# A change to a kernel

A Trainium2 kernel in raw Bass. Each change is traced through the code before it is run; then its result is given, and at the end why.

## The inputs

From the reference program:

~~~python
kernel_name = 'mk_seq_preln_d1_jaxref_r8_4cb5c0'
_drawn_inputs = setup_inputs
def setup_inputs(seed: int=0):
    np.random.seed(seed)
    _w = jnp.asarray
    def _L0_attn_setup():
        import jax, jax.numpy as jnp
        import numpy as np
        HEADS = 16
        DIM_HEAD = 64
        EPS = 1e-08
        key = jax.random.key(seed)
        ks = jax.random.split(key, 5)
        B, N, D = (2, 256, 128)
        inner = HEADS * DIM_HEAD
        return {'x': jax.random.normal(ks[0], (B, N, D), jnp.float32), 'Wq': jax.random.normal(ks[1], (D, inner), jnp.float32) * D ** (-0.5), 'Wkv': jax.random.normal(ks[2], (D, 2 * inner), jnp.float32) * D ** (-0.5), 'Wo': jax.random.normal(ks[3], (inner, D), jnp.float32) * inner ** (-0.5), 'bo': jax.random.normal(ks[4], (D,), jnp.float32) * 0.02}
    _L0_attn_in = _L0_attn_setup()
    def _L0_ffn_setup():
        import jax, jax.numpy as jnp
        import numpy as np
        E, H, I = (8, 128, 64)
        NG, TKG, TOPK = (4, 2, 4)
        SCALE = 2.5
        def _mlp(x, wg, wu, wd):
            return jax.nn.silu(x @ wg) * (x @ wu) @ wd
        key = jax.random.key(seed)
        ks = jax.random.split(key, 8)
        s = 0.02
        return {'hidden_states': jax.random.normal(ks[0], (32, 32, H), jnp.float32), 'gate_w': jax.random.normal(ks[1], (E, H), jnp.float32) * np.float32(np.sqrt(2.0 / H)), 'correction_bias': jnp.zeros((E,), jnp.float32), 'Wg': jax.random.normal(ks[2], (E, H, I), jnp.float32) * s, 'Wu': jax.random.normal(ks[3], (E, H, I), jnp.float32) * s, 'Wd': jax.random.normal(ks[4], (E, I, H), jnp.float32) * s, 'Wg_s': jax.random.normal(ks[5], (H, I), jnp.float32) * s, 'Wu_s': jax.random.normal(ks[6], (H, I), jnp.float32) * s, 'Wd_s': jax.random.normal(ks[7], (I, H), jnp.float32) * s}
    _L0_ffn_in = _L0_ffn_setup()
    _d = {'L0_attn_x': _L0_attn_in['x'], 'L0_attn_Wq': _L0_attn_in['Wq'], 'L0_attn_Wkv': _L0_attn_in['Wkv'], 'L0_attn_Wo': _L0_attn_in['Wo'], 'L0_attn_bo': _L0_attn_in['bo'], 'L0_ffn_gate_w': _L0_ffn_in['gate_w'], 'L0_ffn_correction_bias': _L0_ffn_in['correction_bias'], 'L0_ffn_Wg': _L0_ffn_in['Wg'], 'L0_ffn_Wu': _L0_ffn_in['Wu'], 'L0_ffn_Wd': _L0_ffn_in['Wd'], 'L0_ffn_Wg_s': _L0_ffn_in['Wg_s'], 'L0_ffn_Wu_s': _L0_ffn_in['Wu_s'], 'L0_ffn_Wd_s': _L0_ffn_in['Wd_s']}
    _x0 = _d['L0_attn_x']
    _d['L0_attn_x'] = jax.random.normal(jax.random.fold_in(jax.random.key(seed), 1), (4, 1024, 128), dtype=_x0.dtype)
    del _x0
    return _d
def setup_inputs(seed=0):
    import zlib
    import numpy as np
    out = dict(_drawn_inputs(seed))
    spreads = {'L0_ffn_correction_bias': (0.0, 0.8)}
    factors = {'L0_attn_bo': 2.799,
     'L0_ffn_gate_w': 8.0,
     'L0_ffn_Wg': 8.0,
     'L0_ffn_Wu': 8.0,
     'L0_ffn_Wd': 8.0,
     'L0_ffn_Wg_s': 8.0,
     'L0_ffn_Wu_s': 8.0,
     'L0_ffn_Wd_s': 8.0}
    for name, (base, spread) in spreads.items():
        noise = np.random.default_rng([zlib.crc32(name.encode()), seed]).standard_normal(out[name].shape)
        drawn = base * np.exp(spread * noise) if base else spread * noise
        out[name] = jnp.asarray(drawn.astype(out[name].dtype))
    for name, factor in factors.items():
        out[name] = (out[name] * factor).astype(out[name].dtype)
    return out
~~~

## The kernel

This version passes the check below. Parts that the changes do not touch are left out, as marked.

~~~python
from contextlib import ExitStack
import concourse.bass as bass
from concourse import mybir
from concourse.alu_op_type import AluOpType as ALU
F32 = mybir.dt.float32
F32R = mybir.dt.float32r
ACT = mybir.ActivationFunctionType
AX = mybir.AxisListType
P = 128
BANK = 512
LN_EPS = 1e-5
DEN_EPS = 1e-8
TOPK_EPS = 1e-20
ROUTED_SCALE = 2.5
TOPK, TOP_GROUPS = 4, 2
STEPS = 16
P_SLOTS = 8
PT_SLOTS = 4
LAG_T = 5
LAG_PV = 7
SHARED = {1: ("project", 0), 2: ("q", 0), 4: ("q", 1), 6: ("k", 0), 8: ("k", 1),
          10: ("project", 1), 12: ("v", 0), 14: ("v", 1)}
FILL = {("q", 0): 0, ("q", 1): 1, ("k", 0): 2, ("k", 1): 3, ("v", 0): 4, ("v", 1): 5}
FILLS = len(FILL)
SPLITS = 4
def groups_before(step):
    return sum(1 if s // 2 < 4 else 2 for s in range(step))
GROUPS = groups_before(STEPS)
def at_least(eng, sem, value):
    if isinstance(value, int) and value <= 0:
        return
    eng.wait_ge(sem, value)
def build(nc, x, Wq, Wkv, Wo, bo, gate_wT, bias, Wg, Wu, Wd, Wg_s, Wu_s, Wd_s, out):
    B, N, D = x.shape
    INNER = Wq.shape[1]
    DH = 64
    HP = INNER // P
    PAIRS = B * HP
    TB = N // P
    TILES = B * TB
    E, _, I = Wg.shape
    EI = E * I
    KD = EI // P
    NG = 4
    GS = E // NG
    QSCALE = float(DH) ** -0.5
    HALF = N // 2
    GT = HALF // P
# ... lines 49 to 51 left out
    STACK_DMAS = 12
# ... lines 53 to 55 left out
    with ctx:
        def sb(name, shape, dt=F32):
            return ctx.enter_context(nc.sbuf_tensor(name, shape, dt))
        def pb(name, shape):
            return ctx.enter_context(nc.psum_tensor(name, shape, F32))
        def sem(name):
            return ctx.enter_context(nc.semaphore(name))
        ident = sb("ident", [P, P])
# ... lines 64 to 73 left out
        stream = sb("stream", [P, TILES, D])
        xT = sb("xT", [P, B * N])
        stats = sb("stats", [P, TILES, 6])
# ... lines 77 to 104 left out
        actT = [probs[4 + i][:, 0:(KD + 1) * P] for i in range(2)]
        result = [xcur[i][:, 0:GT * D] for i in range(2)]
# ... lines 107 to 119 left out
        t_ps = [pb(f"t_ps{i}", [P, BANK]) for i in range(2)]
        o_ps = pb("o_ps", [P, BANK])
        m_ps = pb("m_ps", [P, BANK])
        sh_ps = [o_ps, m_ps]
# ... lines 124 to 153 left out
        f_T = sem("f_T")
        f_T_taken = sem("f_T_taken")
        f_logits = sem("f_logits")
        f_scores = sem("f_scores")
# ... lines 158 to 160 left out
        f_up = sem("f_up")
        f_sig = sem("f_sig")
        f_sigw = sem("f_sigw")
        f_silu = sem("f_silu")
        f_act = sem("f_act")
        f_actT = sem("f_actT")
        f_actT_taken = sem("f_actT_taken")
        f_down = sem("f_down")
        f_result = sem("f_result")
        stored = sem("stored")
        block = ctx.enter_context(nc.Block())
        CONST_LOADS = 10
        LOADS = 4
        def half(c):
            return slice(c * HALF, (c + 1) * HALF)
        def tile_cols(t):
            return slice(t * P, (t + 1) * P)
        def all_pairs(eng, pair):
            pair(0, 0, True, False, True)
            with eng.Fori(0, (PAIRS - 2) // 2) as i:
                pair(i * 2 + 1, 1, True, True, True)
                pair(i * 2 + 2, 0, True, True, True)
            pair(PAIRS - 1, 1, True, True, False)
            pair(PAIRS, 0, False, True, False)
        def all_groups(eng, group):
            groups = TILES // GT
            group(-1, 1, False, False, True)
            group(0, 0, True, False, True)
            group(1, 1, True, True, True)
            with eng.Fori(0, (groups - 4) // 2) as i:
                group(i * 2 + 2, 0, True, True, True)
                group(i * 2 + 3, 1, True, True, True)
            group(groups - 2, 0, True, True, True)
            group(groups - 1, 1, True, True, False)
            group(groups, 0, False, True, False)
        def lagging(n, s, lag, cur, prev):
            u = s - lag
            if u >= 0:
                return (n, u, 0) if cur else None
            return (n - 1, u + STEPS, 1) if prev else None
        @block.sync
        def _(sp):
            for b in range(B):
                sp.dma_start(stream[:, b * TB:(b + 1) * TB, :],
                             x_t[:, b * TB:(b + 1) * TB, :]).then_inc(x_loaded[b], 16)
            sp.dma_start(bo_all[:], bo.partition_broadcast(P)).then_inc(w_loaded, 16)
            sp.dma_start(bias_all[:], bias.partition_broadcast(P)).then_inc(w_loaded, 16)
            sp.dma_start(wo[:], Wo_t).then_inc(w_loaded, 16)
            sp.dma_start(wgate[:], gate_wT).then_inc(w_loaded, 16)
            sp.dma_start(wg[:].rearrange("h (e i) -> h e i", e=E),
                         Wg.rearrange("e h i -> h e i")).then_inc(w_loaded, 16)
            sp.dma_start(wu[:].rearrange("h (e i) -> h e i", e=E),
                         Wu.rearrange("e h i -> h e i")).then_inc(w_loaded, 16)
            sp.dma_start(wshared[:, 0:I], Wg_s).then_inc(w_loaded, 16)
            sp.dma_start(wshared[:, I:2 * I], Wu_s).then_inc(w_loaded, 16)
            sp.dma_start(wd[:, 0:KD, :], Wd_t).then_inc(w_loaded, 16)
            sp.dma_start(wd[0:I, KD, :], Wd_s).then_inc(w_loaded, 16)
            def load(parity, c, token):
                sp.dma_start(wcur[parity][:, 0, :], Wq[:, bass.ds(c, P)]).then_inc(pair_loaded[parity], 16)
                sp.dma_start(wcur[parity][:, 1, :], Wkv[:, bass.ds(c, P)]).then_inc(pair_loaded[parity], 16)
                sp.dma_start(wcur[parity][:, 2, :],
                             Wkv[:, INNER:2 * INNER][:, bass.ds(c, P)]).then_inc(pair_loaded[parity], 16)
                sp.dma_start(xcur[parity][:], xT[:, bass.ds(token, N)]).then_inc(pair_loaded[parity], 16)
            def place(m):
                if isinstance(m, int):
                    return m % HP * P, m // HP * N
                return (m & (HP - 1)) * P, ((m >> 3) & (B - 1)) * N
            def stack_q(m, parity):
                for rows, part in ((0, q_high), (DH, q_low)):
                    for h in range(2):
                        sp.dma_start(q_stack[parity][rows:rows + DH, h, :].bitcast(F32),
                                     part[h * DH:(h + 1) * DH, :].bitcast(F32)).then_inc(stacked, 16)
            def stack_k(m, parity):
                for stack, part in ((kh_stack, k_high), (kl_stack, k_low)):
                    for rows in (0, DH):
                        for h in range(2):
                            sp.dma_start(stack[parity][rows:rows + DH, h, :].bitcast(F32),
                                         part[h * DH:(h + 1) * DH, :].bitcast(F32)).then_inc(stacked, 16)
            def prepare(m, parity):
                at_least(sp, low_ready, m * SPLITS + 2)
                stack_q(m, parity)
                at_least(sp, low_ready, m * SPLITS + SPLITS)
                stack_k(m, parity)
            sp.wait_ge(xT_ready, 2 * B)
            for m in range(2):
                load(m, *place(m))
            prepare(0, 0)
            def pair(n, parity, cur, prev, nxt):
                prepare(n + 1, 1 - parity)
                if not isinstance(n, int) or n + 2 < PAIRS:
                    load(parity, *place(n + 2))
            pair(0, 0, True, False, True)
            with sp.Fori(0, (PAIRS - 4) // 2) as i:
                pair(i * 2 + 1, 1, True, True, True)
                pair(i * 2 + 2, 0, True, True, True)
            pair(PAIRS - 3, 1, True, True, True)
            pair(PAIRS - 2, 0, True, True, True)
        @block.gpsimd
        def _(pool):
            nc.gpsimd.memset(ident[:], 0.0)
            nc.gpsimd.memset(causal[:], 1.0)
            nc.gpsimd.memset(earlier[:], 1.0).then_inc(consts_set, 1)
            pool.wait_ge(consts_set, 1)
            nc.gpsimd.affine_select(out=ident[:], in_=ident[:], compare_op=ALU.not_equal, fill=1.0,
                                    base=0, pattern=[[-1, P]], channel_multiplier=1)
            nc.gpsimd.affine_select(out=causal[:], in_=causal[:], compare_op=ALU.is_ge, fill=0.0,
                                    base=0, pattern=[[-1, P]], channel_multiplier=1)
            nc.gpsimd.affine_select(out=earlier[:], in_=earlier[:], compare_op=ALU.is_gt, fill=0.0,
                                    base=0, pattern=[[1, E], [-1, E]],
                                    channel_multiplier=0).then_inc(consts_done, 1)
            pool.wait_ge(w_loaded, CONST_LOADS * 16)
            for b in range(B):
                pool.wait_ge(normed_ready, 2 * b + 2)
                nc.gpsimd.tensor_tensor(
                    stream[:, b * TB:(b + 1) * TB, :], stream[:, b * TB:(b + 1) * TB, :],
                    bo_all[:].unsqueeze(1).to_broadcast([P, TB, D]), ALU.add).then_inc(bo_added, 1)
            def pair(n, parity, cur, prev, nxt):
                if not cur:
                    return
                for s in range(STEPS):
                    t, pr = s // 2, probs[s % P_SLOTS]
                    pool.wait_ge(rden_ready, n * STEPS + s + 1)
                    ins = nc.gpsimd.tensor_tensor(pr[:, 0:P], pr[:, 0:P],
                                                  rden[:, s:s + 1].to_broadcast([P, P]), ALU.mult)
                    if t > 0:
                        ins = nc.gpsimd.tensor_scalar(pr[:, P:(t + 1) * P], pr[:, P:(t + 1) * P],
                                                      rden[:, s:s + 1], 1.0, ALU.mult, ALU.mult)
                    ins.then_inc(scaled, 1)
            all_pairs(pool, pair)
            def weigh(g, par, j):
                n = g * GT + j
                pool.wait_ge(f_sig, n + 1)
                if j == 0:
                    pool.wait_ge(f_weight, g + 1)
                sg = sig[j % 2][:, 0:EI].rearrange("p (e i) -> p e i", e=E)
                nc.gpsimd.tensor_tensor(sg, sg, weight[par][:, j, :].unsqueeze(2).to_broadcast([P, E, I]),
                                        ALU.mult).then_inc(f_sigw, 1)
            with pool.Fori(0, B) as i:
                for par in range(2):
                    for j in range(GT):
                        weigh(i * 2 + par, par, j)
        @block.scalar
        def _(sc):
            sc.wait_ge(var_ready, 1)
            nc.scalar.activation(std[:], var[:], ACT.Sqrt).then_inc(std_ready, 1)
            with sc.Fori(0, B) as b:
                for c in range(2):
                    sc.wait_ge(normed_T, b * 2 + c + 1)
                    nc.scalar.copy(xT[:, bass.ds(b * N + c * HALF, HALF)], t_ps[c][:]).then_inc(xT_ready, 1)
            def take(m, parity, what, c):
                i = FILL[what, c]
                sc.wait_ge(filled, m * FILLS + i + 1)
                if what == "v":
                    if c == 0:
# ... lines 315 to 321 left out
                nc.scalar.activation(high[:, half(c)], m_ps[:], ACT.Copy,
                                     scale=QSCALE if what == "q" else 1.0).then_inc(act_took, 1)
            for what, c in FILL:
                take(0, 0, what, c)
            def exps(n, s):
                t, slot = s // 2, s % P_SLOTS
                if s >= P_SLOTS:
                    at_least(sc, t_ready, n * GROUPS + groups_before(s - P_SLOTS + 1))
                else:
                    at_least(sc, t_ready, (n - 1) * GROUPS + groups_before(s - P_SLOTS + 1 + STEPS))
                sc.wait_ge(max_ready, n * STEPS + s + 1)
                src, dst = s_ps[s % 2], probs[slot]
                if t > 0:
                    nc.scalar.activation(dst[:, 0:t * P], src[:, 0:t * P], ACT.Exp,
                                         bias=neg_max[:, s:s + 1], accum_out=den_left[:, s:s + 1])
                nc.scalar.activation(dst[:, tile_cols(t)], src[:, tile_cols(t)], ACT.Exp,
                                     bias=neg_max[:, s:s + 1]).then_inc(exp_done, 1)
            def take_T(n, u):
                t = u // 2
                at_least(sc, pv_done, n * TB + t - 1)
                for j0 in range(0, t + 1, 4):
                    k = min(4, t + 1 - j0)
                    g = groups_before(u) + j0 // 4
                    sc.wait_ge(t_ready, n * GROUPS + g + 1)
                    nc.scalar.copy(probsT[u % PT_SLOTS][:, j0 * P:(j0 + k) * P],
                                   t_ps[g % 2][:, 0:k * P]).then_inc(t_taken, 1)
            def pair(n, parity, cur, prev, nxt):
                for s in range(STEPS):
                    if cur:
                        exps(n, s)
                    late = lagging(n, s, LAG_T, cur, prev)
                    if late:
                        take_T(late[0], late[1])
                    if s in SHARED and nxt and SHARED[s][0] != "project":
                        take(n + 1, 1 - parity, *SHARED[s])
            all_pairs(sc, pair)
            sc.wait_ge(var_ready, 2)
            nc.scalar.activation(std[:], var[:], ACT.Sqrt).then_inc(std_ready, 1)
            def route_in(g, par):
                sc.wait_ge(f_T, g + 1)
                at_least(sc, f_up, (g - 1) * GT)
                nc.scalar.copy(ffn_T[par], t_ps[0][:]).then_inc(f_T_taken, 1)
                sc.wait_ge(f_logits, g + 1)
                at_least(sc, f_weight, g - 1)
                nc.scalar.activation(scores[par][:].rearrange("p t e -> p (t e)"),
                                     t_ps[1][:, 0:GT * E], ACT.Sigmoid).then_inc(f_scores, 1)
            def expert(g, par, j):
                n, k = g * GT + j, j % 2
                sc.wait_ge(f_up, n + 1)
                at_least(sc, f_silu, n - 1)
                nc.scalar.activation(sig[k][:, 0:EI], s_ps[k][:, 0:EI], ACT.Sigmoid)
                nc.scalar.activation(sig[k][:, EI:EI + I], sh_ps[k][:, 0:I],
                                     ACT.Sigmoid).then_inc(f_sig, 1)
            def expert_T(g, par, j):
                n, k = g * GT + j, j % 2
                at_least(sc, f_down, n - 1)
                sc.wait_ge(f_actT, n + 1)
                nc.scalar.copy(actT[k][:, 0:EI], t_ps[0][:])
                nc.scalar.copy(actT[k][0:I, EI:EI + P], t_ps[1][0:I, 0:P]).then_inc(f_actT_taken, 1)
            def group(g, par, cur, prev, nxt):
                if cur:
                    expert(g, par, 0)
                if prev:
                    expert_T(g - 1, 1 - par, GT - 1)
                if nxt:
                    route_in(g + 1, 1 - par)
                if cur:
                    for j in range(1, GT):
                        expert(g, par, j)
                        expert_T(g, par, j - 1)
                if prev:
                    store(g - 1, 1 - par)
            def store(g, par):
                sc.wait_ge(f_result, g * GT + GT)
                sc.dma_start(out_t[:, bass.ds(g * GT, GT), :],
                             result[par].rearrange("p (t d) -> p t d", d=D)).then_inc(stored, 16)
            all_groups(sc, group)
            sc.wait_ge(stored, TILES // GT * 16)
        @block.vector
        def _(dve):
            links = [0]
            def link(ins):
                links[0] += 1
                ins.then_inc(stat_link, 1)
                dve.wait_ge(stat_link, links[0])
            def spread():
                me, mo = stats[:, :, 1], stats[:, :, 4]
                nc.vector.tensor_tensor(mean2[:], me, mo, ALU.add)
                nc.vector.tensor_tensor(diff[:], me, mo, ALU.subtract)
                link(nc.vector.tensor_tensor(m2[:], stats[:, :, 2], stats[:, :, 5], ALU.add))
                nc.vector.tensor_scalar(mean[:], mean2[:], 0.5, None, ALU.mult)
                link(nc.vector.scalar_tensor_tensor(var[:], diff[:], 0.25, diff[:], ALU.mult, ALU.mult))
                link(nc.vector.scalar_tensor_tensor(var[:], m2[:], 1.0 / D, var[:], ALU.mult, ALU.add))
                nc.vector.tensor_scalar(var[:], var[:], LN_EPS, None, ALU.add).then_inc(var_ready, 1)
            def norm(dst, tile):
                return nc.vector.tensor_scalar(dst, stream[:, bass.ds(tile, 1), :],
                                               mean[:, bass.ds(tile, 1)], rstd[:, bass.ds(tile, 1)],
                                               ALU.subtract, ALU.mult)
            for b in range(B):
                dve.wait_ge(x_loaded[b], 16)
                for t in range(b * TB, (b + 1) * TB):
                    last = nc.vector.bn_stats(stats[:, t, :], stream[:, t, :])
            link(last)
            spread()
            dve.wait_ge(std_ready, 1)
            link(nc.vector.reciprocal(rstd[:], std[:]))
            for b in range(B):
                for c in range(2):
                    if b > 0:
                        dve.wait_ge(normed_T, 2 * b - 1 + c)
                    for t in range(4 * c, 4 * c + 4):
                        tile = b * TB + t
                        last = nc.vector.tensor_scalar(normed[:, t, :], stream[:, tile, :],
                                                       mean[:, tile:tile + 1], rstd[:, tile:tile + 1],
                                                       ALU.subtract, ALU.mult)
                    last.then_inc(normed_ready, 1)
            def low(m, what, c):
                dve.wait_ge(act_took, m * FILLS + FILL[what, c] + 1)
                high, rest = (q_high, q_low) if what == "q" else (k_high, k_low)
                nc.vector.scalar_tensor_tensor(
                    rest[:, half(c)], m_ps[:], QSCALE if what == "q" else 1.0,
                    high[:, half(c)].bitcast(F32), ALU.mult, ALU.subtract).then_inc(low_ready, 1)
            for what, c in FILL:
                if what != "v":
                    low(0, what, c)
            dve.wait_ge(consts_done, 1)
            dve.wait_ge(bo_added, B)
            def row_max(n, s):
                dve.wait_ge(s_ready, n * STEPS + s + 1)
                nc.vector.tensor_reduce(neg_max[:, s:s + 1], s_ps[s % 2][:], AX.X, ALU.max,
                                        negate=True).then_inc(max_ready, 1)
            def diagonal(n, s):
                dve.wait_ge(exp_done, n * STEPS + s + 1)
                blk = probs[s % P_SLOTS][:, tile_cols(s // 2)]
                nc.vector.scalar_tensor_tensor(blk, blk, 1.0, causal[:], ALU.mult, ALU.mult,
                                               accum_out=den_diag[:, s:s + 1]).then_inc(diag_done, 1)
            def denominator(n, s):
                dve.wait_ge(diag_done, n * STEPS + s + 1)
                if s // 2 > 0:
                    ins = nc.vector.tensor_scalar(den[:, s:s + 1], den_left[:, s:s + 1],
# ... lines 462 to 466 left out
            def invert(n, s):
                dve.wait_ge(den_summed, n * STEPS + s + 1)
                nc.vector.reciprocal(rden[:, s:s + 1], den[:, s:s + 1]).then_inc(rden_ready, 1)
            def take_heads(n, par, c):
                dve.wait_ge(pv_done, n * TB + 4 * (c + 1))
                nc.vector.tensor_copy(heads[par][:, half(c)], o_ps[:]).then_inc(o_taken, 1)
            def add(n, c):
                dve.wait_ge(projected, n * 2 + c + 1)
                b = n // HP if isinstance(n, int) else (n >> 3) & (B - 1)
                dst = stream[:, bass.ds(b * TB + 4 * c, 4), :]
                nc.vector.tensor_tensor(dst, m_ps[:].rearrange("p (t d) -> p t d", t=4), dst,
                                        ALU.add).then_inc(added, 1)
            def pair(n, parity, cur, prev, nxt):
                for s in range(STEPS):
                    if cur:
                        row_max(n, s)
                    late = lagging(n, s, 2, cur, prev)
                    if late:
                        denominator(late[0], late[1])
                    late1 = lagging(n, s, 1, cur, prev)
                    if late1:
                        diagonal(late1[0], late1[1])
                    if late:
                        invert(late[0], late[1])
                    if prev and s in (2, 11):
                        add(n - 1, 0 if s == 2 else 1)
                    if nxt and s in (3, 5, 7, 9):
                        low(n + 1, *SHARED[s - 1])
                    if cur and s == 15:
                        take_heads(n, parity, 0)
                    if prev and s == 7:
                        take_heads(n - 1, 1 - parity, 1)
            all_pairs(dve, pair)
            dve.wait_ge(added, 2 * PAIRS)
            for t in range(TILES):
                last = nc.vector.bn_stats(stats[:, t, :], stream[:, t, :])
            link(last)
            spread()
            dve.wait_ge(std_ready, 2)
            link(nc.vector.reciprocal(rstd[:], std[:]))
            def norm_group(g, par):
                at_least(dve, f_T, g - 1)
                for j in range(GT):
                    tile = g * GT + j
                    if isinstance(tile, int):
                        src = stream[:, tile, :]
                        mu, rs = mean[:, tile:tile + 1], rstd[:, tile:tile + 1]
                    else:
                        src = stream[:, bass.ds(tile, 1), :].rearrange("p a d -> p (a d)")
                        mu, rs = mean[:, bass.ds(tile, 1)], rstd[:, bass.ds(tile, 1)]
                    last = nc.vector.tensor_scalar(ffn_in[par][:, j, :], src, mu, rs,
                                                   ALU.subtract, ALU.mult)
                last.then_inc(f_normed, 1)
            def route(g, par):
                ROUTE_LINKS = 15
                count = [0]
                def then(ins):
                    count[0] += 1
                    ins.then_inc(g_link, 1)
                    dve.wait_ge(g_link, g * ROUTE_LINKS + count[0])
                dve.wait_ge(f_scores, g + 1)
                sc_ = scores[par][:]
                then(nc.vector.tensor_tensor(biased[:], sc_,
                                             bias_all[:].unsqueeze(1).to_broadcast([P, GT, E]), ALU.add))
                pairs_ = biased[:].rearrange("p t (g s) -> p t g s", s=GS)
                then(nc.vector.tensor_tensor(group_score[:], pairs_[:, :, :, 0], pairs_[:, :, :, 1],
                                             ALU.add))
                def rank(values, n, tie, above, rank_, before):
                    other = values.unsqueeze(2).to_broadcast([P, GT, n, n])
                    own = values.unsqueeze(3).to_broadcast([P, GT, n, n])
                    nc.vector.tensor_tensor(above[:], other, own, ALU.is_gt)
                    then(nc.vector.tensor_tensor(tie[:], other, own, ALU.is_equal))
                    then(nc.vector.tensor_tensor(tie[:], tie[:],
                                                 before.unsqueeze(1).to_broadcast([P, GT, n, n]),
                                                 ALU.mult))
                    then(nc.vector.tensor_tensor(above[:], above[:], tie[:], ALU.add))
                    then(nc.vector.tensor_reduce(rank_[:], above[:], AX.X, ALU.add))
                rank(group_score[:], NG, tie_g, above_g, rank_g, earlier[:, 0:NG, 0:NG])
                then(nc.vector.tensor_scalar(keep_g[:], rank_g[:], float(TOP_GROUPS), None, ALU.is_lt))
                then(nc.vector.tensor_tensor(choice[:].rearrange("p t (g s) -> p t g s", s=GS), pairs_,
                                             keep_g[:].unsqueeze(3).to_broadcast([P, GT, NG, GS]),
                                             ALU.mult))
                rank(choice[:], E, tie_e, above_e, rank_e, earlier[:])
                then(nc.vector.scalar_tensor_tensor(picked[:], rank_e[:], float(TOPK), sc_, ALU.is_lt,
                                                    ALU.mult))
                then(nc.vector.tensor_reduce(total[:], picked[:], AX.X, ALU.add))
                nc.vector.tensor_scalar(total[:], total[:], TOPK_EPS, None, ALU.add).then_inc(g_link, 1)
                count[0] += 1
                dve.wait_ge(g_link, g * ROUTE_LINKS + count[0])
                assert count[0] == ROUTE_LINKS, count[0]
                nc.vector.reciprocal(rtotal[:], total[:]).then_inc(f_rtotal, 1)
                dve.wait_ge(f_rtotal, g + 1)
                at_least(dve, f_sigw, (g - 1) * GT)
                nc.vector.scalar_tensor_tensor(weight[par][:], picked[:], ROUTED_SCALE,
                                               rtotal[:].unsqueeze(2).to_broadcast([P, GT, E]),
                                               ALU.mult, ALU.mult).then_inc(f_weight, 1)
            def activate(g, par, j):
                n, k = g * GT + j, j % 2
                dve.wait_ge(f_sig, n + 1)
                dve.wait_ge(f_sigw, n + 1)
                at_least(dve, f_actT, n - 1)
                nc.vector.tensor_tensor(act[k][:, 0:EI], s_ps[k][:, 0:EI], sig[k][:, 0:EI], ALU.mult)
                nc.vector.tensor_tensor(act[k][:, EI:EI + I], sh_ps[k][:, 0:I],
                                        sig[k][:, EI:EI + I], ALU.mult).then_inc(f_silu, 1)
                dve.wait_ge(f_silu, n + 1)
                nc.vector.tensor_tensor(act[k][:, 0:EI], s_ps[k][:, EI:2 * EI], act[k][:, 0:EI], ALU.mult)
                nc.vector.tensor_tensor(act[k][:, EI:EI + I], sh_ps[k][:, I:2 * I],
                                        act[k][:, EI:EI + I], ALU.mult).then_inc(f_act, 1)
            def finish(g, par, j):
                n = g * GT + j
                dve.wait_ge(f_down, n + 1)
                if j == 0:
                    at_least(dve, stored, (g - 1) * 16)
                if isinstance(n, int):
                    src = stream[:, n, :]
                else:
                    src = stream[:, bass.ds(n, 1), :].rearrange("p a d -> p (a d)")
                nc.vector.tensor_tensor(result[par][:, tile_cols(j)], t_ps[1][:, P:2 * P], src, ALU.add)\
                    .then_inc(f_result, 1)
            def group(g, par, cur, prev, nxt):
                if cur:
                    activate(g, par, 0)
                if prev:
                    finish(g - 1, 1 - par, GT - 1)
                if nxt:
                    norm_group(g + 1, 1 - par)
                if cur:
                    activate(g, par, 1)
                    finish(g, par, 0)
                if nxt:
                    route(g + 1, 1 - par)
                if cur:
                    for j in range(2, GT):
                        activate(g, par, j)
                        finish(g, par, j - 1)
            all_groups(dve, group)
        @block.tensor
        def _(pe):
            pe.wait_ge(consts_done, 1)
            for b in range(B):
                for c in range(2):
                    pe.wait_ge(normed_ready, 2 * b + c + 1)
                    if b > 0:
                        pe.wait_ge(xT_ready, 2 * b - 1 + c)
                    for j in range(4):
                        last = nc.tensor.transpose(t_ps[c][:, tile_cols(j)], normed[:, 4 * c + j, :],
                                                   ident[:])
                    last.then_inc(normed_T, 1)
            def fill(m, parity, what, c):
                if what == "v":
                    for j in range(4):
                        last = nc.tensor.matmul(m_ps[:, tile_cols(j)], xcur[parity][:, tile_cols(4 * c + j)],
                                                wcur[parity][:, 2, :], start=True, stop=True)
                else:
                    last = nc.tensor.matmul(m_ps[:], wcur[parity][:, 0 if what == "q" else 1, :],
                                            xcur[parity][:, half(c)], start=True, stop=True)
                last.then_inc(filled, 1)
            pe.wait_ge(pair_loaded[0], LOADS * 16)
            for what, c in FILL:
# ... lines 626 to 631 left out
            def scores_of(n, parity, s):
# ... lines 633 to 637 left out
                for c in range(2):
                    nc.tensor.matmul(s_ps[s % 2][:, half(c)], qs, kh_stack[parity][:, h, half(c)],
                                     start=True, stop=False)
                    last = nc.tensor.matmul(s_ps[s % 2][:, half(c)], qs, kl_stack[parity][:, h, half(c)],
                                            start=False, stop=True)
                last.then_inc(s_ready, 1)
            def transposes(n, u):
                pe.wait_ge(scaled, n * STEPS + u + 1)
                t = u // 2
                for j0 in range(0, t + 1, 4):
                    g = groups_before(u) + j0 // 4
                    at_least(pe, t_taken, n * GROUPS + g - 1)
                    for j in range(j0, min(j0 + 4, t + 1)):
                        last = nc.tensor.transpose(t_ps[g % 2][:, tile_cols(j - j0)],
                                                   probs[u % P_SLOTS][:, tile_cols(j)], ident[:])
                    last.then_inc(t_ready, 1)
            def values(n, parity, t):
                pe.wait_ge(t_taken, n * GROUPS + groups_before(2 * t + 2))
# ... lines 656 to 659 left out
                for j in range(t + 1):
                    for h in range(2):
                        last = nc.tensor.matmul(
                            o_ps[h * DH:(h + 1) * DH, tile_cols(t % 4)], v[parity][:, j, h * DH:(h + 1) * DH],
                            probsT[(2 * t + h) % PT_SLOTS][:, tile_cols(j)], start=(j == 0), stop=(j == t))
                last.then_inc(pv_done, 1)
            def project(n, parity, c):
                pe.wait_ge(o_taken, n * 2 + c + 1)
# ... lines 668 to 671 left out
                for j in range(4):
                    last = nc.tensor.matmul(m_ps[:, tile_cols(j)], heads[parity][:, tile_cols(4 * c + j)],
                                            w, start=True, stop=True)
                last.then_inc(projected, 1)
            def shared(n, parity, s, cur, prev, nxt):
                what, c = SHARED[s]
                if what == "project":
                    if not prev:
                        return
                    if c == 0 and cur:
                        pe.wait_ge(act_took, n * FILLS + FILLS)
                    elif c == 0:
                        pe.wait_ge(added, 2 * (n - 1))
                    elif nxt:
                        pe.wait_ge(low_ready, (n + 1) * SPLITS + SPLITS)
                    else:
                        pe.wait_ge(added, 2 * (n - 1) + 1)
                    project(n - 1, 1 - parity, c)
                    return
                if not nxt:
                    return
                i = FILL[what, c]
                if i == 0:
                    before = (n + 1) // 2 if isinstance(n, int) else (n + 1) >> 1
                    pe.wait_ge(pair_loaded[1 - parity], before * LOADS * 16 + LOADS * 16)
                    if prev:
                        pe.wait_ge(added, 2 * (n - 1) + 1)
                    else:
                        pe.wait_ge(act_took, (n + 1) * FILLS)
                elif i < SPLITS:
                    pe.wait_ge(low_ready, (n + 1) * SPLITS + i)
                elif i == SPLITS:
                    pe.wait_ge(low_ready, (n + 1) * SPLITS + SPLITS)
                    at_least(pe, added, 2 * n)
                else:
                    pe.wait_ge(act_took, (n + 1) * FILLS + i)
                fill(n + 1, 1 - parity, what, c)
            def pair(n, parity, cur, prev, nxt):
                for s in range(STEPS):
                    if cur:
                        scores_of(n, parity, s)
                    late = lagging(n, s, LAG_T, cur, prev)
                    if late:
                        transposes(late[0], late[1])
                    late = lagging(n, s, LAG_PV, cur, prev)
                    if late and late[1] % 2 == 1:
                        values(late[0], parity ^ late[2], late[1] // 2)
                    if s in SHARED:
                        shared(n, parity, s, cur, prev, nxt)
            all_pairs(pe, pair)
            def route_in(g, par):
                pe.wait_ge(f_normed, g + 1)
                at_least(pe, f_result, (g - 1) * GT)
                at_least(pe, f_actT_taken, (g - 1) * GT)
                for j in range(GT):
                    last = nc.tensor.transpose(t_ps[0][:, tile_cols(j)], ffn_in[par][:, j, :], ident[:])
                last.then_inc(f_T, 1)
                pe.wait_ge(f_T_taken, g + 1)
                for j in range(GT):
                    last = nc.tensor.matmul(t_ps[1][:, j * E:(j + 1) * E], ffn_T[par][:, tile_cols(j)],
                                            wgate[:], start=True, stop=True)
                last.then_inc(f_logits, 1)
            def up(g, par, j):
                n, k = g * GT + j, j % 2
                at_least(pe, f_act, n - 1)
                hT = ffn_T[par][:, tile_cols(j)]
                nc.tensor.matmul(s_ps[k][:, 0:EI], hT, wg[:], start=True, stop=True)
                nc.tensor.matmul(s_ps[k][:, EI:2 * EI], hT, wu[:], start=True, stop=True)
                nc.tensor.matmul(sh_ps[k][:, 0:2 * I], hT, wshared[:], start=True,
                                 stop=True).then_inc(f_up, 1)
            def down(g, j, scored):
                n, k = g * GT + j, j % 2
                pe.wait_ge(f_act, n + 1)
                at_least(pe, f_actT_taken, n)
                at_least(pe, f_result, n)
                at_least(pe, f_scores, scored)
                for b in range(KD):
                    nc.tensor.transpose(t_ps[0][:, tile_cols(b)], act[k][:, tile_cols(b)], ident[:])
                nc.tensor.transpose(t_ps[1][0:I, 0:P], act[k][:, EI:EI + I], ident[:])\
                    .then_inc(f_actT, 1)
                pe.wait_ge(f_actT_taken, n + 1)
                for b in range(KD):
                    nc.tensor.matmul(t_ps[1][:, P:2 * P], actT[k][:, tile_cols(b)], wd[:, b, :],
                                     start=(b == 0), stop=False)
                nc.tensor.matmul(t_ps[1][:, P:2 * P], actT[k][0:I, EI:EI + P], wd[0:I, KD, :],
                                 start=False, stop=True).then_inc(f_down, 1)
            def group(g, par, cur, prev, nxt):
                if cur:
                    up(g, par, 0)
                if prev:
                    down(g - 1, GT - 1, g + 1 if cur else g)
                if nxt:
                    route_in(g + 1, 1 - par)
                if cur:
                    for j in range(1, GT):
                        up(g, par, j)
                        down(g, j - 1, g + 2 if nxt else g + 1)
            all_groups(pe, group)
_INS = ["L0_attn_x", "L0_attn_Wq", "L0_attn_Wkv", "L0_attn_Wo", "L0_attn_bo", "L0_ffn_gate_w",
        "L0_ffn_correction_bias", "L0_ffn_Wg", "L0_ffn_Wu", "L0_ffn_Wd", "L0_ffn_Wg_s",
        "L0_ffn_Wu_s", "L0_ffn_Wd_s"]
def kernel(**inputs):
    import concourse.bacc as bacc
    import numpy as np
    from concourse.bass_utils import run_bass_kernel_spmd
    nc = bacc.Bacc("TRN2", target_bir_lowering=False, num_devices=1)
    arrays, args = {}, []
    for name in _INS:
# ... lines 780 to 784 left out
        args.append(nc.dram_tensor(f"in_{name}", a.shape, mybir.dt.from_np(a.dtype),
                                   kind="ExternalInput").ap())
    out = nc.dram_tensor("out", inputs["L0_attn_x"].shape, F32, kind="ExternalOutput").ap()
# ... lines 788 to 791 left out
~~~

## The check

Each version is built for the chip and then run in the instruction-level simulator with its race detector on. The run must end, and the outputs must be finite and agree with the reference within bounds. A version can fail by a data race, a semaphore race, a deadlock, NaN or inf, wrong values, a read of memory that it has not written, or a refusal by the build. The simulator fills memory that was never written with NaN and refuses most reads of bytes that still belong to an earlier tile. The race detector takes semaphore waits and drains, with what follows from them, as order. Queue order serves between TensorE's matmuls and transposes, except in the row-tile case below; on another engine it does not order a compute instruction's write after an earlier compute instruction's read, whatever the distance. It also counts as data races, when nothing orders them, two engines on one PSUM bank and 32-partition quadrant, reads included; two matmuls from different row tiles of one tiling mode into one bank and quadrant; and two Pool instructions in which different Q7 cores both read or both write the same 16 partitions, the cores being counted from each operand's start partition. A wait on an engine's compute instruction covers its earlier compute instructions. Most reads of SBUF or PSUM bytes last written under another tensor's name are refused, padding included.

## Change 1, to the kernel above

~~~diff
--- before.py
+++ after.py
@@ -17,7 +17,9 @@
 P_SLOTS = 8
 PT_SLOTS = 4
 LAG_T = 5
+LAG_COPY = 4
 LAG_PV = 7
+LAG_DOWN = 2
 SHARED = {1: ("project", 0), 2: ("q", 0), 4: ("q", 1), 6: ("k", 0), 8: ("k", 1),
           10: ("project", 1), 12: ("v", 0), 14: ("v", 1)}
 FILL = {("q", 0): 0, ("q", 1): 1, ("k", 0): 2, ("k", 1): 3, ("v", 0): 4, ("v", 1): 5}
@@ -193,6 +195,10 @@
             group(groups - 2, 0, True, True, True)
             group(groups - 1, 1, True, True, False)
             group(groups, 0, False, True, False)
+        def before(g, j, cur, prev):
+            if j >= LAG_DOWN:
+                return (g, j - LAG_DOWN) if cur else None
+            return (g - 1, j - LAG_DOWN + GT) if prev else None
         def lagging(n, s, lag, cur, prev):
             u = s - lag
             if u >= 0:
@@ -349,7 +355,7 @@
                 for s in range(STEPS):
                     if cur:
                         exps(n, s)
-                    late = lagging(n, s, LAG_T, cur, prev)
+                    late = lagging(n, s, LAG_COPY, cur, prev)
                     if late:
                         take_T(late[0], late[1])
                     if s in SHARED and nxt and SHARED[s][0] != "project":
@@ -357,40 +363,45 @@
             all_pairs(sc, pair)
             sc.wait_ge(var_ready, 2)
             nc.scalar.activation(std[:], var[:], ACT.Sqrt).then_inc(std_ready, 1)
-            def route_in(g, par):
+            def route_copy(g, par):
                 sc.wait_ge(f_T, g + 1)
                 at_least(sc, f_up, (g - 1) * GT)
                 nc.scalar.copy(ffn_T[par], t_ps[0][:]).then_inc(f_T_taken, 1)
+            def route_score(g, par):
                 sc.wait_ge(f_logits, g + 1)
                 at_least(sc, f_weight, g - 1)
                 nc.scalar.activation(scores[par][:].rearrange("p t e -> p (t e)"),
                                      t_ps[1][:, 0:GT * E], ACT.Sigmoid).then_inc(f_scores, 1)
-            def expert(g, par, j):
+            def expert(g, j):
                 n, k = g * GT + j, j % 2
                 sc.wait_ge(f_up, n + 1)
                 at_least(sc, f_silu, n - 1)
                 nc.scalar.activation(sig[k][:, 0:EI], s_ps[k][:, 0:EI], ACT.Sigmoid)
                 nc.scalar.activation(sig[k][:, EI:EI + I], sh_ps[k][:, 0:I],
                                      ACT.Sigmoid).then_inc(f_sig, 1)
-            def expert_T(g, par, j):
+            def expert_T(g, j):
                 n, k = g * GT + j, j % 2
                 at_least(sc, f_down, n - 1)
                 sc.wait_ge(f_actT, n + 1)
                 nc.scalar.copy(actT[k][:, 0:EI], t_ps[0][:])
-                nc.scalar.copy(actT[k][0:I, EI:EI + P], t_ps[1][0:I, 0:P]).then_inc(f_actT_taken, 1)
+                nc.scalar.copy(actT[k][0:I, EI:EI + P], sh_ps[k][0:I, 2 * I:2 * I + P])\
+                    .then_inc(f_actT_taken, 1)
             def group(g, par, cur, prev, nxt):
-                if cur:
-                    expert(g, par, 0)
-                if prev:
-                    expert_T(g - 1, 1 - par, GT - 1)
-                if nxt:
-                    route_in(g + 1, 1 - par)
-                if cur:
-                    for j in range(1, GT):
-                        expert(g, par, j)
-                        expert_T(g, par, j - 1)
-                if prev:
-                    store(g - 1, 1 - par)
+                if not cur and nxt:
+                    route_copy(g + 1, 1 - par)
+                    route_score(g + 1, 1 - par)
+                for j in range(GT):
+                    late = before(g, j, cur, prev)
+                    if late:
+                        expert_T(*late)
+                    if cur:
+                        expert(g, j)
+                    if cur and nxt and j == 1:
+                        route_copy(g + 1, 1 - par)
+                    if cur and nxt and j == 2:
+                        route_score(g + 1, 1 - par)
+                    if prev and j == 2:
+                        store(g - 1, 1 - par)
             def store(g, par):
                 sc.wait_ge(f_result, g * GT + GT)
                 sc.dma_start(out_t[:, bass.ds(g * GT, GT), :],
@@ -417,10 +428,13 @@
                 return nc.vector.tensor_scalar(dst, stream[:, bass.ds(tile, 1), :],
                                                mean[:, bass.ds(tile, 1)], rstd[:, bass.ds(tile, 1)],
                                                ALU.subtract, ALU.mult)
+            def statistics(tiles):
+                for t in tiles:
+                    last = nc.vector.bn_stats(stats[:, t, :], stream[:, t, :])
+                return last
             for b in range(B):
                 dve.wait_ge(x_loaded[b], 16)
-                for t in range(b * TB, (b + 1) * TB):
-                    last = nc.vector.bn_stats(stats[:, t, :], stream[:, t, :])
+                last = statistics(range(b * TB, (b + 1) * TB))
             link(last)
             spread()
             dve.wait_ge(std_ready, 1)
@@ -492,15 +506,15 @@
                         add(n - 1, 0 if s == 2 else 1)
                     if nxt and s in (3, 5, 7, 9):
                         low(n + 1, *SHARED[s - 1])
+                    if cur and not nxt and s < 3 * TB // 2:
+                        statistics(range(2 * s, 2 * s + 2))
                     if cur and s == 15:
                         take_heads(n, parity, 0)
                     if prev and s == 7:
                         take_heads(n - 1, 1 - parity, 1)
             all_pairs(dve, pair)
             dve.wait_ge(added, 2 * PAIRS)
-            for t in range(TILES):
-                last = nc.vector.bn_stats(stats[:, t, :], stream[:, t, :])
-            link(last)
+            link(statistics(range(TILES - TB, TILES)))
             spread()
             dve.wait_ge(std_ready, 2)
             link(nc.vector.reciprocal(rstd[:], std[:]))
@@ -560,7 +574,7 @@
                 nc.vector.scalar_tensor_tensor(weight[par][:], picked[:], ROUTED_SCALE,
                                                rtotal[:].unsqueeze(2).to_broadcast([P, GT, E]),
                                                ALU.mult, ALU.mult).then_inc(f_weight, 1)
-            def activate(g, par, j):
+            def activate(g, j):
                 n, k = g * GT + j, j % 2
                 dve.wait_ge(f_sig, n + 1)
                 dve.wait_ge(f_sigw, n + 1)
@@ -584,21 +598,19 @@
                 nc.vector.tensor_tensor(result[par][:, tile_cols(j)], t_ps[1][:, P:2 * P], src, ALU.add)\
                     .then_inc(f_result, 1)
             def group(g, par, cur, prev, nxt):
-                if cur:
-                    activate(g, par, 0)
-                if prev:
-                    finish(g - 1, 1 - par, GT - 1)
-                if nxt:
+                if not cur and nxt:
                     norm_group(g + 1, 1 - par)
-                if cur:
-                    activate(g, par, 1)
-                    finish(g, par, 0)
-                if nxt:
                     route(g + 1, 1 - par)
-                if cur:
-                    for j in range(2, GT):
-                        activate(g, par, j)
-                        finish(g, par, j - 1)
+                for j in range(GT):
+                    late = before(g, j, cur, prev)
+                    if late:
+                        finish(late[0], par if late[0] is g else 1 - par, late[1])
+                    if cur:
+                        activate(g, j)
+                    if cur and nxt and j == 0:
+                        norm_group(g + 1, 1 - par)
+                    if cur and nxt and j == 2:
+                        route(g + 1, 1 - par)
             all_groups(dve, group)
         @block.tensor
         def _(pe):
@@ -719,53 +731,65 @@
                     if s in SHARED:
                         shared(n, parity, s, cur, prev, nxt)
             all_pairs(pe, pair)
-            def route_in(g, par):
+            def route_T(g, par):
                 pe.wait_ge(f_normed, g + 1)
-                at_least(pe, f_result, (g - 1) * GT)
                 at_least(pe, f_actT_taken, (g - 1) * GT)
                 for j in range(GT):
                     last = nc.tensor.transpose(t_ps[0][:, tile_cols(j)], ffn_in[par][:, j, :], ident[:])
                 last.then_inc(f_T, 1)
+            def route_logits(g, par):
                 pe.wait_ge(f_T_taken, g + 1)
+                at_least(pe, f_result, (g - 1) * GT + 1)
                 for j in range(GT):
                     last = nc.tensor.matmul(t_ps[1][:, j * E:(j + 1) * E], ffn_T[par][:, tile_cols(j)],
                                             wgate[:], start=True, stop=True)
                 last.then_inc(f_logits, 1)
             def up(g, par, j):
                 n, k = g * GT + j, j % 2
+                if j == 0:
+                    pe.wait_ge(f_T_taken, g + 1)
                 at_least(pe, f_act, n - 1)
                 hT = ffn_T[par][:, tile_cols(j)]
                 nc.tensor.matmul(s_ps[k][:, 0:EI], hT, wg[:], start=True, stop=True)
                 nc.tensor.matmul(s_ps[k][:, EI:2 * EI], hT, wu[:], start=True, stop=True)
+                at_least(pe, f_actT_taken, n - 1)
                 nc.tensor.matmul(sh_ps[k][:, 0:2 * I], hT, wshared[:], start=True,
                                  stop=True).then_inc(f_up, 1)
-            def down(g, j, scored):
+            def act_T(g, j, routed):
                 n, k = g * GT + j, j % 2
                 pe.wait_ge(f_act, n + 1)
                 at_least(pe, f_actT_taken, n)
+                at_least(pe, f_T_taken, routed)
+                for b in range(KD):
+                    nc.tensor.transpose(t_ps[0][:, tile_cols(b)], act[k][:, tile_cols(b)], ident[:])
+                nc.tensor.transpose(sh_ps[k][0:I, 2 * I:2 * I + P], act[k][:, EI:EI + I], ident[:])\
+                    .then_inc(f_actT, 1)
+            def down(g, j, scored):
+                n, k = g * GT + j, j % 2
+                pe.wait_ge(f_actT_taken, n + 1)
                 at_least(pe, f_result, n)
                 at_least(pe, f_scores, scored)
-                for b in range(KD):
-                    nc.tensor.transpose(t_ps[0][:, tile_cols(b)], act[k][:, tile_cols(b)], ident[:])
-                nc.tensor.transpose(t_ps[1][0:I, 0:P], act[k][:, EI:EI + I], ident[:])\
-                    .then_inc(f_actT, 1)
-                pe.wait_ge(f_actT_taken, n + 1)
                 for b in range(KD):
                     nc.tensor.matmul(t_ps[1][:, P:2 * P], actT[k][:, tile_cols(b)], wd[:, b, :],
                                      start=(b == 0), stop=False)
                 nc.tensor.matmul(t_ps[1][:, P:2 * P], actT[k][0:I, EI:EI + P], wd[0:I, KD, :],
                                  start=False, stop=True).then_inc(f_down, 1)
             def group(g, par, cur, prev, nxt):
-                if cur:
-                    up(g, par, 0)
-                if prev:
-                    down(g - 1, GT - 1, g + 1 if cur else g)
-                if nxt:
-                    route_in(g + 1, 1 - par)
-                if cur:
-                    for j in range(1, GT):
+                if not cur and nxt:
+                    route_T(g + 1, 1 - par)
+                    route_logits(g + 1, 1 - par)
+                for j in range(GT):
+                    late = before(g, j, cur, prev)
+                    if late:
+                        act_T(*late, g + 2 if (nxt and j >= 2) else g + 1 if cur else g)
+                    if cur:
                         up(g, par, j)
-                        down(g, j - 1, g + 2 if nxt else g + 1)
+                    if late:
+                        down(*late, g + 2 if (nxt and j >= 3) else g + 1 if cur else g)
+                    if cur and nxt and j == 1:
+                        route_T(g + 1, 1 - par)
+                    if cur and nxt and j == 2:
+                        route_logits(g + 1, 1 - par)
             all_groups(pe, group)
 _INS = ["L0_attn_x", "L0_attn_Wq", "L0_attn_Wkv", "L0_attn_Wo", "L0_attn_bo", "L0_ffn_gate_w",
         "L0_ffn_correction_bias", "L0_ffn_Wg", "L0_ffn_Wu", "L0_ffn_Wd", "L0_ffn_Wg_s",
~~~

### Trace

1. The hunks in order.
 - Constants: `LAG_COPY = 4`, `LAG_DOWN = 2`.
 - Helper `before`: gives the expert tile two places back.
 - ACT attention: `take_T` moves from lag 5 to lag 4 (t_ps, probsT, t_ready, t_taken, pv_done).
 - ACT FFN: `route_in` is split in two. `expert_T` reads `sh_ps[k][0:I, 2*I:2*I+P]` instead of `t_ps[1]`. `store` moves to j == 2.
 - DVE: helper `statistics`; 24 `bn_stats` move into the last pair. `finish` lags by two and `norm_group`/`route` move.
 - PE: `route_T`/`route_logits` and `act_T`/`down` are split, with new waits on f_T_taken, f_actT_taken and f_result.

2. Sizes: B=4, TB=8, TILES=32, PAIRS=32, GT=4, so 8 FFN groups. EI=512, KD=4, I=64. Columns 128:256 of `sh_ps[k]` fit its 512-column bank.

3. Lag 4: does ACT block before PE can serve it? ACT step s waits for t_ready of u=s-4, which PE issues at step s+1 after `scores_of(s+1)`. Part of `scores_of` is left out. Its slot `s_ps[(s+1)%2]` was last exponentiated as s-1, already issued. `scaled` for u=s-4 comes from DVE step s-2, whose earlier `low` calls need ACT takes no later than step s-4 or so. At s=2, `take_T(n-1,14)` needs PE step 3, and PE step 2's fill of q0 does not need that take. The pv_done wait for u=2t needs `values(t-2)`, at PE step 2t+4, ahead of the transpose at step 2t+5. The drain pair gives u=12..15 at s=0..3. No cycle appears in the printed lines.

4. Statistics: in pair 31 (`cur and not nxt`), s=0..11 covers tiles 0..23, and tiles 24..31 follow `added >= 64`. Are tiles 0..23 final? `b = n // HP` makes pair 23 the last writer of batch 2. PE waits on `added` in later pairs, and DVE waits on PE's s_ready after that, so the adds are ordered before the reads. Adds during pair 31 touch batch 3 only. The old reads of `stats` were closed by `link` in the first `spread`; `link(statistics(...))` covers the 24 earlier instructions.

5. `sh_ps[k]`: can the new transpose meet another reader in the bank? `act_T(n)` waits `f_act, n + 1`, so DVE has finished its reads, and ACT's sigmoid came before them through f_sig. `expert_T(n)` waits f_actT. `up(n+2)` waits `f_actT_taken, n - 1`, here n+1, before its shared matmul; ACT's next sigmoid follows f_up. Each access has an ordering line.

6. `t_ps[0]`: `act_T(g-1,3)`, `route_T(g+1)`, `act_T(g,0)` alternate. `route_T(g+1)` waits f_actT_taken 4g, which is the copy of (g-1,3). `act_T(g,0)` waits f_T_taken g+2. In group 0, `up(0,0)` waits f_T_taken 1 before `route_T(1)`. In group 7 the value is 8, all route copies. Closed.

7. `t_ps[1]`: `route_logits(g+1)` waits f_result 4g+1, so `finish(g,0)` has read. `down(g,1)` waits f_scores g+2 and f_result 4g+1. `down(g,0)` precedes the new logits and needs only g+1. The accumulation group in `down` is four plus one consecutive matmuls, so no `start=True` falls inside it.

8. SBUF buffers. `ffn_T`: `route_copy(g+1)` waits f_up 4g and PE's `up(g+1,0)` waits f_T_taken. `actT[k]`: `expert_T(n)` waits f_down n-1. `act[k]`: `activate(n)` waits f_actT n-1. `sig[k]`: f_silu n-1, with Pool's f_sigw before it. `weight`: f_sigw 4g. `picked`: DVE's later f_sigw wait follows Pool's f_weight wait.

9. Does the FFN order cycle? At j=2 PE runs `act_T(g,0)`, `up(g,2)`, `down(g,0)`, logits. ACT runs `expert_T(g,0)`, `expert(g,2)`, score, store. DVE runs `finish(g,0)`, `activate(g,2)`, `route(g+1)`. Each wait looks to an instruction earlier in this interleaving, so there is none. In `finish`, `late[0] is g` holds for the same object and fails for `g - 1`, inside Fori as well, so parity is right.

10. `result` and `stored`. `finish(g,0)` waits `stored, (g - 1) * 16`, meant to say that store(g-2), which reads the same `result[par]`, is complete. Can store(g-1) already be adding to `stored` when this wait is pending? Its own wait is f_result 4g, which `finish(g-1,3)` meets, before `finish(g,0)` on DVE.
 - Old code: store(g-1) came after `expert_T(g,2)`, needing f_act of (g,2), hence `activate(g,2)`, which follows `finish(g,0)`. Ordered.
 - New, groups 1..6: the store follows `route_score(g+1)`, needing f_logits, hence f_result 4g+1, hence `finish(g,0)`. Ordered.

11. Group 7 has `nxt` False, so `if cur and nxt and j == 2` removes `route_score`. ACT at j=2 runs `expert_T(7,0)`, `expert(7,2)`, store(6). `expert_T(7,0)` needs f_actT 29 (`activate(7,0)`). `expert(7,2)` needs f_up 31 and f_silu 29; `up(7,2)` needs f_act 29 and f_actT_taken 29. Store(6) needs f_result 28, `finish(6,3)` at DVE j=1. None requires `finish(7,0)`.

12. So while DVE stands at or before `stored >= 96`, store(5) may be in flight (80 guaranteed by the wait in `finish(6,0)`) and store(6) may be issued too. Does another wait prove store(5) complete? ACT waits on `stored` only at the end (128), and DVE's only wait for 96 is this one. Does the shared ACT queue help? The Trainium skill, DMA page, states that completion is not FIFO per issuing engine and that two DMAs in flight on one semaphore can fill each other's count. Fifteen increments of store(5) plus one of store(6) reach 96, and `finish(7,0)` may then overwrite `result[1]` while store(5) reads it. Different increments can meet the wait.

13. The last store: store(7) needs f_result 32, after the wait for 96. The final wait for 128 takes the sum of all stores, so it is unambiguous.

14. Weighing: bank, SBUF and deadlock checks all closed. The one open place is the moved `store` in group 7, where the removed `expert_T(7,2)` dependency was the order and the logits path that replaces it elsewhere is absent. That ambiguity exists however quickly store(5) finishes; the possible overwrite of `result[1]` is its consequence. The forecast is a semaphore race on `stored`.

Verdict before the run: it fails with a semaphore race (chance of passing: 22 in 100).

### Result

The version failed with a semaphore race.

~~~text
SemaphoreRace: DVE (I-3331) waits for semaphore $150 stored >= 96, which can be met by Activation (I-1661) (incremented it to 96) and also by Activation (I-1695) (incremented it to 112): on hardware the wait may pass after either.
~~~

## Trying a fix

Steps 11 and 12 found it: DVE's `stored >= 96` is the wait in `finish(7, 0)`; Activation's increment to 96 is store(5), that to 112 store(6). Store(6) must follow that wait, so a followed store has to count the next group's first `f_result` too.

~~~diff
--- before.py
+++ after.py
@@ -402,7 +402,7 @@
                         route_score(g + 1, 1 - par)
                     if prev and j == 2:
-                        store(g - 1, 1 - par)
-            def store(g, par):
-                sc.wait_ge(f_result, g * GT + GT)
+                        store(g - 1, 1 - par, 1 if cur else 0)
+            def store(g, par, extra):
+                sc.wait_ge(f_result, g * GT + GT + extra)
                 sc.dma_start(out_t[:, bass.ds(g * GT, GT), :],
                              result[par].rearrange("p (t d) -> p t d", d=D)).then_inc(stored, 16)
~~~

Store(6) now needs f_result 29, raised by `finish(7, 0)` after its wait for 96. Other groups already had that order, and store(7) keeps f_result 32. The new risk is a deadlock: `finish(7, 0)` needs `down(7, 0)`, whose copy `expert_T(7, 0)` precedes the store on ACT, and store(5), issued in group 6. No cycle appears. A second fault in a left-out line remains possible. Chance of passing: 90 in 100.

The patched version passed the check.

The pass confirms that an order between the wait in `finish(7, 0)` and store(6) closes the race; nothing was run on a chip. The patch cures it. Given up is the overlap in group 7: store(6), and ACT work queued behind it, now waits for `finish(7, 0)`. "Store(6) must follow that wait" is too strict: ACT could instead wait for `stored >= 96` before it issues store(6), which would order store(6)'s increments after those of store(5), or the two stores could use separate semaphores.

## Why change 1 failed

The rule that decides the case is the race detector's: a wait for a count must not be open to an increment that is ordered neither after the wait nor after the increments it counted. The DMA page of the Trainium skill gives the chip's side, so a chip could overwrite `result[1]` while store(5) reads it (not run). Before the change, `expert_T(g, par, j - 1)` for (7,2) stood ahead of store(6) and needed `activate` of (7,2), issued after `finish(7,0)`.

The trace in hindsight. The forecast was right. Steps 11 and 12 decided it. Recounted: (7-1)\*16 = 96, (6-1)\*16 = 80, 6\*4+4 = 28, and `before(7,1)` gives (6,3). Step 10 holds for groups 1 to 6, since `route_logits(g+1)` waits 4g+1. Step 3 rested partly on the left-out lines of `scores_of`; the patched version keeps the lag and bank changes and passes, which settles those doubts for the simulator only. The possible overwrite in step 12 is a consequence of the same fault, and the order that the patch adds removes it.

To carry over. When a DMA store is moved earlier on its queue, check in every group, the last with `nxt` False included, that the next store's increment is still ordered after each wait for the previous one or after the previous store's increments, or that the two use separate semaphores.
